# Index columns used by the tail series of row gathers in a graph-network kernel

A Trainium2 kernel in Tile, reviewed for correctness before it was run.

## The reference

~~~python
import numpy as np
import jax
import jax.numpy as jnp
def _softmax(x, axis=-1):
    return jax.nn.softmax(x, axis=axis)
def _gelu(x):
    return jax.nn.gelu(x, approximate=True)
def _silu(x):
    return jax.nn.silu(x)
def _sigmoid(x):
    return jax.nn.sigmoid(x)
def _layernorm(x, axis=-1, eps=1e-05):
    m = jnp.mean(x, axis=axis, keepdims=True)
    v = jnp.var(x, axis=axis, keepdims=True)
    return (x - m) / jnp.sqrt(v + eps)
def _scatter_add(tgt, idx, src, axis=0):
    return tgt.at[idx].add(src)
def _segment_sum(src, seg, n):
    return jax.ops.segment_sum(src, seg, n)
kernel_name = 'mk_gnn_resnorm_d1_gnn_r8_304728'
def setup_inputs(seed: int=0):
    np.random.seed(seed)
    _w = jnp.asarray
    def _rec_inputs():
        import jax
        import jax.numpy as jnp
        _gk = jax.random.key(seed)
        x = -0.000202 + 1 * jax.random.normal(jax.random.fold_in(_gk, 1), (12500, 64), jnp.float32)
        src = jax.random.randint(jax.random.fold_in(_gk, 2), (400000,), 0, 12500, jnp.int32)
        dst = jax.random.randint(jax.random.fold_in(_gk, 3), (400000,), 0, 12500, jnp.int32)
        _o = jnp.argsort(dst, stable=True)
        src = src[_o]
        dst = dst[_o]
        edge_attr_16 = 0.000196303 + 1.00016 * jax.random.normal(jax.random.fold_in(_gk, 11), (400000, 16), jnp.float32)
        return (x, src, dst, edge_attr_16)
    x, src, dst, edge_attr_16 = _rec_inputs()
    def _L0_gnn_setup():
        import jax, jax.numpy as jnp
        import numpy as np
        N_NODES = 12500
        N_EDGES = 200000
        HIDDEN = 64
        EDGE_DIM = 16
        key = jax.random.key(seed)
        ks = jax.random.split(key, 9)
        x = jax.random.normal(ks[0], (N_NODES, HIDDEN), dtype=jnp.float32)
        edge_index = jax.random.randint(ks[1], (2, N_EDGES), 0, N_NODES, dtype=jnp.int32)
        edge_attr = jax.random.normal(ks[2], (N_EDGES, EDGE_DIM), dtype=jnp.float32)
        s1 = 1.0 / np.sqrt(HIDDEN * 2 + EDGE_DIM)
        s2 = 1.0 / np.sqrt(HIDDEN)
        s3 = 1.0 / np.sqrt(HIDDEN * 2)
        W1 = jax.random.uniform(ks[3], (HIDDEN * 2 + EDGE_DIM, HIDDEN), jnp.float32, -s1, s1)
        b1 = jax.random.uniform(ks[4], (HIDDEN,), jnp.float32, -s1, s1)
        W2 = jax.random.uniform(ks[5], (HIDDEN, HIDDEN), jnp.float32, -s2, s2)
        b2 = jax.random.uniform(ks[6], (HIDDEN,), jnp.float32, -s2, s2)
        W3 = jax.random.uniform(ks[7], (HIDDEN * 2, HIDDEN), jnp.float32, -s3, s3)
        b3 = jax.random.uniform(ks[8], (HIDDEN,), jnp.float32, -s3, s3)
        return {'x': x, 'edge_index': edge_index, 'edge_attr': edge_attr, 'W1': W1, 'b1': b1, 'W2': W2, 'b2': b2, 'W3': W3, 'b3': b3}
    _L0_gnn_all = _L0_gnn_setup()
    _L0_gnn_in = {k: v for k, v in _L0_gnn_all.items() if k in ('W1', 'b1', 'W2', 'b2', 'W3', 'b3')}
    del _L0_gnn_all
    return {'x': x, 'src': src, 'dst': dst, 'edge_attr_16': edge_attr_16, 'L0_gnn_W1': _L0_gnn_in['W1'], 'L0_gnn_b1': _L0_gnn_in['b1'], 'L0_gnn_W2': _L0_gnn_in['W2'], 'L0_gnn_b2': _L0_gnn_in['b2'], 'L0_gnn_W3': _L0_gnn_in['W3'], 'L0_gnn_b3': _L0_gnn_in['b3']}
def reference(x, src, dst, edge_attr_16, L0_gnn_W1, L0_gnn_b1, L0_gnn_W2, L0_gnn_b2, L0_gnn_W3, L0_gnn_b3):
    import jax
    import jax.numpy as jnp
    def _L0_gnn_ref(x, edge_index, edge_attr, W1, b1, W2, b2, W3, b3):
        import jax, jax.numpy as jnp
        import numpy as np
        N_NODES = 12500
        N_EDGES = 200000
        HIDDEN = 64
        EDGE_DIM = 16
        src, dst = (edge_index[0], edge_index[1])
        m_in = jnp.concatenate([x[src], x[dst], edge_attr], axis=-1)
        h = jax.nn.silu(m_in @ W1 + b1)
        messages = jax.nn.silu(h @ W2 + b2)
        agg = jax.ops.segment_sum(messages, dst, num_segments=x.shape[0])
        node_in = jnp.concatenate([x, agg], axis=-1)
        return jax.nn.silu(node_in @ W3 + b3)
    edge_index = jnp.stack([src, dst])
    x = _layernorm(x + _L0_gnn_ref(x, edge_index, edge_attr_16, L0_gnn_W1, L0_gnn_b1, L0_gnn_W2, L0_gnn_b2, L0_gnn_W3, L0_gnn_b3), axis=-1)
    return x
_drawn_inputs = setup_inputs
def setup_inputs(seed=0):
    import zlib
    import numpy as np
    out = dict(_drawn_inputs(seed))
    spreads = {}
    factors = {}
    for name, (base, spread) in spreads.items():
        noise = np.random.default_rng([zlib.crc32(name.encode()), seed]).standard_normal(out[name].shape)
        drawn = base * np.exp(spread * noise) if base else spread * noise
        out[name] = jnp.asarray(drawn.astype(out[name].dtype))
    for name, factor in factors.items():
        out[name] = (out[name] * factor).astype(out[name].dtype)
    return out
~~~

## The kernel before

This version read memory that it had not written, or went out of bounds:

~~~text
RuntimeError: Attempt to read data for sbuf tensor sc_193197 (id: 2315) accessed memory that's potentially conflicting with
  - sc_145025 (line 104, id: 1762)
~~~

Parts that the change does not touch are left out, as marked.

~~~python
from contextlib import ExitStack
import concourse.bass as bass
import concourse.tile as tile
from concourse import mybir
from concourse.bass import ds
from concourse.masks import make_identity
from concourse._compat import with_exitstack
F32 = mybir.dt.float32
BF16 = mybir.dt.bfloat16
I32 = mybir.dt.int32
U8 = mybir.dt.uint8
AF = mybir.ActivationFunctionType
OP = mybir.AluOpType
AX = mybir.AxisListType
PSUM = bass.MemoryType.PSUM
DRAM = bass.MemoryType.DRAM
ENG = mybir.EngineType
P = 128
G = 4
CT = 24
OT = 8
S = 48
SCT = 240
AHEAD = 3
SECOND = 2
THIRD = 4
LAST = 6
RAW = 12
BEGIN = 6
TABLES = 7
ACOLS = (48, 32)
VCOLS = (32, 0, 32, 32)
ROWS = (256, 15)
VRATE = (27, 10)
LOADS = (16, 32)
XADDR = 16640
X2ADDR = XADDR + 50528
AADDR = X2ADDR + 50016
HALF = 6144
OVER = 304
TURN = 195
QUIET = 3
DRAIN = 8
LAG = CT * P // 32
AHEADS = 256
U = 125
NACC = 4
GAHEAD = 2
@with_exitstack
def kernel_body(
    ctx: ExitStack,
    tc: tile.TileContext,
    x: bass.AP,
    xt: bass.AP,
    xt2: bass.AP,
    src_c: bass.AP,
    src_row: bass.AP,
    src_pair: bass.AP,
    dst_c: bass.AP,
    dst_row: bass.AP,
    attr_t: bass.AP,
    attr_2: bass.AP,
    base: bass.AP,
    w1: bass.AP,
    b1: bass.AP,
    w2: bass.AP,
    b2: bass.AP,
    w3: bass.AP,
    b3: bass.AP,
    out: bass.AP,
    edges: int,
):
    nc = tc.nc
    N, D = x.shape
    const = ctx.enter_context(tc.tile_pool(name="const", bufs=1))
    dram = ctx.enter_context(tc.tile_pool(name="dram", bufs=1, space=DRAM))
    pa = dram.tile([N, D], F32, name="pa")
    badi = const.tile([1, 1], I32, name="badi")
    ident = const.tile([P, P], F32, name="ident")
    make_identity(nc, ident)
    identb = const.tile([P, P], BF16, name="identb")
# ... lines 82 to 86 left out
def windows(ctx, tc, ident, identb, badi, pa, x, xt, xt2, src_c, src_row, src_pair, dst_c, dst_row, attr_t, attr_2, base, w1, b1, w2, b2, w3, b3, out, edges):
    nc = tc.nc
    N, D = x.shape
    NP = xt.shape[1]
    A = attr_t.shape[0]
    TILES = edges // P
    NO = base.shape[1]
    STEP = CT * P * N // edges
    assert 2 * (S + A) == P and N + S <= NP
    E = 2 * S
    const = ctx.enter_context(tc.tile_pool(name="fconst", bufs=1))
    fast = ctx.enter_context(tc.tile_pool(name="fast", bufs=1))
    scp = ctx.enter_context(tc.tile_pool(name="scp", bufs=3))
    srcs = {}
    def sources(k, part=None):
        n = min(SCT, TILES - k * SCT)
        if k not in srcs:
            srcs[k] = scp.tile([P, SCT], I32, name="sc")
# ... lines 105 to 107 left out
    bi = fast.tile([1, NO], I32, name="bi")
    nc.sync.dma_start(bi, base)
    w1ab = const.tile([D, 2, D], F32, name="w1ab")
    nc.sync.dma_start(w1ab, w1[0:2 * D, :].rearrange("(s k) m -> k s m", k=D))
    dcp = ctx.enter_context(tc.tile_pool(name="dcp", bufs=2))
    dcs = {}
    def dests(k, part=None):
        n = min(SCT, TILES - k * SCT)
        if k not in dcs:
            dcs[k] = dcp.tile([P, SCT], I32, name="dc")
# ... lines 118 to 120 left out
    left = const.tile([1, 2, D], F32, name="left")
    nc.scalar.dma_start(left[:, 0, :], b2.rearrange("(o k) -> o k", o=1))
    nc.scalar.dma_start(left[:, 1, :], b3.rearrange("(o k) -> o k", o=1))
    w1d = const.tile([P, P], F32, name="w1d")
    nc.vector.memset(w1d, 0.0)
    w2d = const.tile([P, P], F32, name="w2d")
    nc.vector.memset(w2d, 0.0)
    w3s = const.tile([P, D], F32, name="w3s")
# ... lines 129 to 131 left out
    XC = 2048
    xs = fast.tile([P, NP], F32, name="xs")
    x2 = fast.tile([P, N], F32, name="x2")
# ... lines 135 to 145 left out
    w3x = const.tile([D, D], F32, name="w3x")
    b3r = const.tile([3, G, D], BF16, name="b3r")
    b2p = const.tile([3, 2, D], BF16, name="b2p")
    for s in range(3):
        part = const.tile([1, 2, D], BF16, name=f"part{s}")
# ... lines 151 to 154 left out
    b2r = const.tile([3, OT, D], BF16, name="b2r")
    one3 = const.tile([3, P], BF16, name="one3")
    nc.vector.memset(one3, 1.0)
    ones = const.tile([1, P], F32, name="ones")
    nc.vector.memset(ones, 1.0)
    onec = const.tile([P, 1], F32, name="onec")
    nc.vector.memset(onec, 1.0)
    zero = const.tile([P, 1], F32, name="zero")
    nc.vector.memset(zero, 0.0)
    mis = ctx.enter_context(tc.tile_pool(name="mis", bufs=2, space=PSUM))
    def table(c):
        n = min(8 * P, N - c)
        ps = mis.tile([P, 8, D], F32, name="mm")
# ... lines 168 to 179 left out
    NA = max(HALF + OVER, N - HALF + S)
    agg = fast.tile([P, NA], F32, name="agg")
    bf = fast.tile([1, NO], F32, name="bf")
    nc.vector.tensor_copy(bf, bi)
    rowi = fast.tile([P, S], I32, name="rowi")
    nc.gpsimd.iota(rowi, pattern=[[1, S]], base=0, channel_multiplier=0)
    coli = fast.tile([P, 1], I32, name="coli")
    nc.gpsimd.iota(coli, pattern=[[0, 1]], base=0, channel_multiplier=1)
    half = fast.tile([P, 2], I32, name="half")
    nc.vector.tensor_scalar(half[:, 0:1], coli, 1, None, op0=OP.arith_shift_right)
    nc.vector.tensor_scalar(half[:, 1:2], coli, 1, None, op0=OP.bitwise_and)
    colf = fast.tile([P, 2], F32, name="colf")
    nc.vector.tensor_copy(colf, half)
    mask = fast.tile([P, P], F32, name="mask")
# ... lines 194 to 196 left out
    wb = fast.tile([P, NO], F32, name="wb")
    wps = ctx.enter_context(tc.tile_pool(name="wps", bufs=1, space=PSUM))
    wrow = wps.tile([P, 512], F32, name="wrow")
    row = wrow[:, :S]
    nc.vector.tensor_copy(row, rowi)
    pb = mis.tile([P, NO], F32, name="mm")
# ... lines 203 to 225 left out
    w1bb = fast.tile([D + 1, 2, D], F32, name="w1bb")
# ... lines 227 to 229 left out
    for k in range(3):
        t = fast.tile([D + 1, 2 * S], F32, name=f"xr{k}")
# ... lines 232 to 234 left out
    for k in range(3):
        t = fast.tile([P, P], F32, name=f"xw{k}")
# ... lines 237 to 244 left out
    with tc.tile_pool(name="gat", bufs=AHEAD + 2) as gat, \
            tc.tile_pool(name="hot", bufs=2) as hot, \
            tc.tile_pool(name="ehp", bufs=THIRD + 3) as ehp, \
            tc.tile_pool(name="work", bufs=SECOND + 1) as work, \
            tc.tile_pool(name="msg", bufs=THIRD - SECOND + 1) as msg, \
            tc.tile_pool(name="ps1", bufs=2, space=PSUM) as ps1, \
            tc.tile_pool(name="ps2", bufs=1, space=PSUM) as ps2, \
            tc.tile_pool(name="psh", bufs=1, space=PSUM) as psh, \
            tc.tile_pool(name="psa", bufs=1, space=PSUM) as psa, \
            tc.tile_pool(name="cx", bufs=6) as cx, tc.tile_pool(name="cxi", bufs=6) as cxi, \
            tc.tile_pool(name="rx", bufs=2) as rx, tc.tile_pool(name="rxi", bufs=2) as rxi, \
            tc.tile_pool(name="nx", bufs=2) as nx, tc.tile_pool(name="nv", bufs=1) as nv:
        got, loaded, made = {}, {}, {}
        xb, x2b = xs.bitcast(U8), x2.bitcast(U8)
        start = fast.tile([1, 8], F32, name="start")
# ... lines 260 to 282 left out
        def columns(o, eng, part):
# ... lines 284 to 287 left out
            while lo < hi:
# ... lines 289 to 293 left out
                if key not in cols:
                    cols[key] = cx.tile([P, P], F32, name="cx")
                t = cols[key].bitcast(U8)
                _, regs = nc.values_load_multi_w_load_instructions(
                    indices[eng, j][0:1, e0:e0 + n], engines=(eng,), min_val=XADDR,
                    max_val=X2ADDR + 4 * (N - 1), skip_runtime_bounds_check_because="src names a node")
                def at(i, u, a):
                    return u[:, ds(regs[i].with_bounds(min_val=a, max_val=a + 4 * (N - 1)) - a, 4)]
                def word(i, u, a):
                    o = (regs[i] - a).with_bounds(min_val=0, max_val=4 * (N - 1), guaranteed_mod_val=0, out_of_modulus=4)
                    return u[:, ds(o, 4)].bitcast(F32)
                for i in range(n):
# ... lines 306 to 311 left out
                    else:
                        nc.vector.tensor_tensor(t[:, 4 * k:4 * k + 4], at(i, xb, XADDR), at(i + 4, x2b, X2ADDR), op=OP.max)
                lo += n
        rpairs = []
# ... lines 316 to 322 left out
        def rows(o):
            for n in range(rcount(o), rcount(o + 1)):
# ... lines 325 to 327 left out
                if e == 0:
                    single[rpairs[j]] = rx.tile([P, 2, D], F32, name="rx")
# ... lines 330 to 339 left out
        def rload(o):
            yes, j = rbegun(o)
            if yes:
                rindex[j] = rxi.tile([1, 2 * P], I32, name="rxi")
# ... lines 344 to 354 left out
        def index(o):
            for eng, j in begun(o):
                t = cxi.tile([1, 2 * P], I32, name="cxi")
# ... lines 358 to 367 left out
        sums = psa.tile([P, 4, S], F32, name="pg")
        def gather(o):
            c, t0, n, first, last = octs[o]
            ga = gat.tile([P, OT, D], F32, name="ga")
# ... lines 372 to 374 left out
            for i in range(n):
                if i // 2 < len(slots[o]) + (o in rpairs):
                    continue
                nc.gpsimd.indirect_dma_start(
                    out=ga[:, i, :], out_offset=None, in_=x if o < RAW else pa[:, :],
                    in_offset=bass.IndirectOffsetOnAxis(ap=sc[:, i:i + 1], axis=0))
            got[o] = ga
        def bases(eng, o):
            n = min(4, NO - o)
            at, least, most = (bi8, 0, 8 * (N - 1)) if eng == ENG.SP else (bi, AADDR, AADDR + 4 * (NA - S))
            _, regs = nc.values_load_multi_w_load_instructions(
                at[0:1, o:o + n], engines=(eng,), min_val=least, max_val=most,
                skip_runtime_bounds_check_because="dst names a node")
            for i in range(n):
# ... lines 389 to 395 left out
        def window_product(o):
            pw = mis.tile([P, P], F32, name="mm")
# ... lines 398 to 402 left out
        def load(c, o0=0, o1=CT // OT):
            if c not in loaded:
                loaded[c] = hot.tile([P, CT // 2 * P], F32, name="oh")
# ... lines 406 to 409 left out
        def compare_nodes(o):
            c, t0, n, first, last = octs[o]
            eh = ehp.tile([P, OT // 2, S, 2], F32, name="eh")
            rel = dcs[t0 // SCT].bitcast(F32)
            t0 = t0 % SCT
            def compare(i, k, s, w):
                at = t0 + 2 * i + s
                nc.vector.tensor_tensor(eh[:, i:i + k, :, s:s + w], row[:, None, :, None].to_broadcast([P, k, S, w]),
                                        rel[:, at:at + k * w].rearrange("p (i s) -> p i s", s=w)[:, :, None, :].to_broadcast([P, k, S, w]),
                                        op=OP.is_equal)
            k = n // 2
# ... lines 421 to 425 left out
        def turn(o):
            n = octs[o][2]
            eh = hots[o][0].bitcast(BF16).rearrange("p i s (t w) -> p i (s t) w", w=2)
            ph = psh.tile([P, OT // 2, P], F32, name="ph")
# ... lines 430 to 442 left out
        def first_layer(o):
# ... lines 444 to 448 left out
            p1 = ps1.tile([P, OT // 2, P], F32, name="p1")
            if o < RAW:
# ... lines 451 to 454 left out
                pt = mis.tile([P, OT // 2, P], F32, name="mm")
                for i in range(c, k):
                    nc.tensor.transpose(pt[:, i, :], ga[:, 2 * i:2 * i + 2, :].rearrange("p s d -> p (s d)"), ident)
                xg = msg.tile([P, OT // 2, P], F32, name="m")
# ... lines 459 to 462 left out
                for i in range(c, k):
                    g2 = single.pop(o) if o in rpairs and i == c else ga[:, 2 * i:2 * i + 2, :]
                    nc.tensor.matmul(p1[:, i, :], g2.rearrange("p s d -> p (s d)"), ident,
                                     is_transpose=True, start=(i == c), stop=False, skip_group_check=True)
                for i, eng in enumerate(slots[o]):
                    nc.tensor.matmul(p1[:, i, :], w1d, cols.pop((eng, o)), start=False, stop=False, skip_group_check=True)
                nc.tensor.matmul(p1[:, :k], xw[o % 3], oh, start=False, stop=True, skip_group_check=True)
            columns(o, ENG.Activation, 0)
            h = work.tile([P, OT // 2, P], F32, name="h")
            nc.scalar.activation(h[:, :k], p1[:, :k], AF.Silu)
            made[o] = h, eh
        def second_layer(o):
            c, t0, n, first, last = octs[o]
            n2 = n + n % 2
            k = n2 // 2
            h, eh = made.pop(o)
            p2 = ps2.tile([P, OT, D], F32, name="p2")
            nc.tensor.matmul(p2[:, :n2, :], one3, b2r[:, :n2, :], start=True, stop=False, skip_group_check=True)
            for i in range(k):
                nc.tensor.matmul(p2[:, 2 * i:2 * i + 2, :].rearrange("p s d -> p (s d)"), h[:, i, :], w2d,
                                 start=False, stop=(i == k - 1), skip_group_check=True)
            columns(o + 1, ENG.Activation, 1)
            m = msg.tile([P, OT, D], F32, name="m")
            nc.scalar.activation(m[:, :n2], p2[:, :n2], AF.Silu)
            made[o] = m, eh
        def add_up(o):
            c, t0, n, first, last = octs[o]
            m, eh = made.pop(o)
            pg = sums[:, o % 4, :]
            for i in range(n):
                s = i % 2
                nc.tensor.matmul(pg[s * D:(s + 1) * D, :], m[:, i, :], eh[:, i // 2, :, s],
                                 start=(i < 2), stop=(i >= n - 2), skip_group_check=True)
        def clear(a, b):
            nc.vector.memset(agg[:, a:b], 0.0)
        def add_window(o):
            if o == TURN:
                nc.vector.tensor_copy(agg[:, :OVER], agg[:, HALF:HALF + OVER])
                clear(HALF, NA)
            a = agg.bitcast(U8)[:, ds((winreg.pop((ENG.DVE, o)) - AADDR).with_bounds(min_val=0, max_val=4 * (NA - S), guaranteed_mod_val=0, out_of_modulus=4), 4 * S)].bitcast(F32)
            nc.vector.tensor_tensor(a, a, sums[:, o % 4, :], op=OP.add)
        groups = [(c, min(G * P, N - c)) for c in range(0, N, G * P)]
        assert HALF % (G * P) == 0 and N <= 2 * HALF + G * P
        NG = len(groups)
        RB = 5
        v = nv.tile([P, 2 * RB, G, D], F32, name="v")
        mv = nv.tile([P, NG * G, 2], F32, name="mv")
        rstd = nv.tile([P, NG * G], F32, name="rstd")
        eps = nv.tile([P, 1], F32, name="eps")
        LP = -(-TILES // SCT)
        nodes = {}
        def node_load(q):
            c, n = groups[q]
            xa = nx.tile([P, G, D], F32, name="xa")
            nc.sync.dma_start(xa[:n // G], x[c:c + n, :].rearrange("(p i) d -> p i d", i=G))
            nodes.setdefault(q, {})["xa"] = xa
        acc = wrow[:, 256:256 + G * D].rearrange("p (i d) -> p i d", i=G)
        def node_begin(q, acc):
            p = groups[q][1] // G
            assert p * G == groups[q][1]
            nodes.setdefault(q, {})["acc"] = acc
            nc.tensor.matmul(acc[:p], one3[:, :p], b3r, start=True, stop=False, skip_group_check=True)
        def node_x(q, i):
            c, n = groups[q]
            xv = xs[0:D, c:c + n].rearrange("k (p i) -> k i p", i=G)
            nc.tensor.matmul(nodes[q]["acc"][:n // G, i, :], xv[:, i], w3x, start=False, stop=False, skip_group_check=True)
        def node_sums(q, i):
            c, n = groups[q]
            a = c if c < HALF else c - HALF
            av = agg[:, a:a + n].rearrange("k (p i) -> k i p", i=G)
            nc.tensor.matmul(nodes[q]["acc"][:n // G, i, :], av[:, i], w3s, start=False, stop=(i == G - 1),
                             skip_group_check=True)
        def node_silu(q):
            p = groups[q][1] // G
            z = nx.tile([P, G, D], F32, name="z")
            nc.scalar.activation(z[:p], nodes[q]["acc"][:p], AF.Silu)
            nodes[q]["z"] = z
        def node_add(q):
            p = groups[q][1] // G
            of = nodes.pop(q)
            nc.vector.tensor_add(v[:p, q % (2 * RB)], of["xa"][:p], of["z"][:p])
        def node_stats(q, i):
            p = groups[q][1] // G
            st = nx.tile([P, 6], F32, name="st")
            nc.vector.bn_stats(st[:p], v[:p, q % (2 * RB), i, :])
            nc.vector.bn_aggr(mv[:p, q * G + i, :], st[:p])
        def root(q0, q1):
            nc.scalar.activation(rstd[:, q0 * G:q1 * G], mv[:, q0 * G:q1 * G, 1], AF.Sqrt, bias=eps)
        def inverse(q0, q1):
            nc.vector.reciprocal(rstd[:, q0 * G:q1 * G], rstd[:, q0 * G:q1 * G])
        def divide(q, i):
            p = groups[q][1] // G
            vi = v[:p, q % (2 * RB), i, :]
            j = q * G + i
            nc.vector.tensor_scalar(vi, vi, mv[:p, j, 0:1], rstd[:p, j:j + 1], op0=OP.subtract, op1=OP.mult)
        def store(q):
            c, n = groups[q]
            to, p = out[c:c + n, :].rearrange("(p i) d -> p i d", i=G), n // G
            for a, b in ((0, p // 16 * 16), (p // 16 * 16, p)):
                if b > a:
                    nc.sync.dma_start(to[a:b], v[a:b, q % (2 * RB)])
        due = [-(-(c + n + LAG) // STEP) for c, n in groups]
        NCH = octs[-1][0] + 1
        lead = {c: o for o, (c, t, n, first, last) in enumerate(octs) if first}
        todo = {}
        def later(o, f, *a):
            todo.setdefault(min(o, NO), []).append((f, a))
        early = sum(d < NCH for d in due)
        batches = [(q, min(q + RB, early - 1)) for q in range(0, early - 1, RB)]
        rest = early - 1
        for q in range(rest):
            o = lead[due[q]] + LAST - 1
            later(o - G, node_begin, q, acc)
            for i in range(G):
                later(o - G + i, node_x, q, i)
                later(o + i, node_sums, q, i)
                later(o + G + 1 + i, node_stats, q, i)
            later(o - 1, node_load, q)
            later(o + G, node_silu, q)
            if groups[q][0] < HALF:
                later(o + 2 * G, clear, max(groups[q][0], OVER), groups[q][0] + G * P)
            todo[o + G + 1].insert(0, (node_add, (q,)))
        for q0, q1 in batches:
            o = lead[due[q1 - 1]] + LAST + 2 * G
            dense = q1 == rest
            later(o, root, q0, q1)
            later(o + 1, inverse, q0, q1)
            for r in range(q1 - q0):
                for i in range(G):
                    later(o + 1 + (r if dense else G * r + i), divide, q0 + r, i)
                later(o + 1 + (r if dense else G * r + G), store, q0 + r)
        def limits():
            lag = xs[:, :-(-NO // (3 * S)) * 3 * S]
            for k in range(0, NO, 3 * S):
                nc.vector.tensor_scalar(lag[:, k:k + 3 * S].rearrange("p (c t) -> p c t", t=3), rowi[:, :, None].to_broadcast([P, S, 3]),
                                        float(STEP), float(STEP * (k // 3)), op0=OP.mult, op1=OP.add)
            lag = lag[:, :NO]
            nc.vector.tensor_tensor(lag, lag, wb, op=OP.subtract)
            lim = nv.tile([P, 4], F32, name="lim")
            nc.vector.tensor_reduce(lim[:, 0:1], lims[:, 0, :], AX.X, OP.min)
            nc.vector.tensor_reduce(lim[:, 1:2], lims[:, 1, :], AX.X, OP.max)
            nc.vector.tensor_reduce(lim[:, 2:3], lag, AX.X, OP.max)
            nc.vector.tensor_reduce(lim[:, 3:4], lag, AX.X, OP.min)
            bad = nv.tile([P, 4], F32, name="bad")
            nc.vector.tensor_scalar(bad[:, 3:4], lim[:, 3:4], float(-AHEADS), None, op0=OP.is_lt)
            nc.vector.tensor_scalar(bad[:, 0:1], lim[:, 0:1], 0.0, None, op0=OP.is_lt)
            nc.vector.tensor_scalar(bad[:, 1:2], lim[:, 1:2], float(S - 1), None, op0=OP.is_gt)
            nc.vector.tensor_scalar(bad[:, 2:3], lim[:, 2:3], float(LAG), None, op0=OP.is_gt)
            return bad
        def probe():
            at = srcs[(TILES - 1) // SCT]
            def series(k, to, frm, **kw):
                for i in range(6):
                    nc.gpsimd.indirect_dma_start(
                        out=to(i), out_offset=None, in_=frm,
                        in_offset=bass.IndirectOffsetOnAxis(ap=at[:k, i:i + 1], axis=0), **kw)
            more = gat.tile([P, OT, D], F32, name="ga")
            b16 = more.bitcast(BF16)
            flat = more.rearrange("p t d -> p (t d)")
            tab = pa[:, :]
            series(128, lambda i: more[:, i, :], tab)
            series(128, lambda i: more[:, i, :], tab, oob_is_err=False)
            series(128, lambda i: more[:, i, :], tab, bounds_check=N - 1, oob_is_err=False)
            series(128, lambda i: more[:, i, :], tab, bounds_check=N - 1)
            series(128, lambda i: b16[:, i, :], tab.bitcast(BF16))
            series(128, lambda i: more.bitcast(U8)[:, i, :], tab.bitcast(U8))
            for k in (127, 120, 112, 96, 80, 64):
                series(k, lambda i: more[:k, i, :], tab)
            series(128, lambda i: flat[:, 64 * i:64 * i + 128], tab.rearrange("(n t) d -> n (t d)", t=2), bounds_check=N // 2 - 1, oob_is_err=False)
            series(128, lambda i: flat[:, 64 * i:64 * i + 32], tab.rearrange("n (t d) -> (n t) d", t=2))
            series(128, lambda i: flat[:, 64 * i:64 * i + 16], tab.rearrange("n (t d) -> (n t) d", t=4))
        def verdict(bad):
            pc = mis.tile([1, 4], F32, name="mm")
            nc.tensor.matmul(pc, onec, bad, start=True, stop=True)
            bs = nv.tile([1, 1], F32, name="bs")
            nc.vector.tensor_reduce(bs, pc, AX.X, OP.add)
            nc.vector.tensor_copy(badi, bs)
        def times(lags):
            at = {}
            for o in range(NO):
                at.setdefault(o + lags.get(NO - 1 - o, lags[None]), []).append(o)
            return at
        seconds = times({None: SECOND, **{k: 1 for k in range(DRAIN)}})
        adds = times({None: THIRD, **{k: 2 for k in range(DRAIN)}})
        folds = times({None: LAST, **{k: 3 for k in range(DRAIN)}})
        assert DRAIN >= 7 and CT // OT == 3
        for o in range(min(AHEAD, NO)):
            gather(o)
        window_load(0)
        window_product(0)
        window_copy(0)
        load(0, 0, 1)
        load(0, 1, 3)
        window_load(1)
        window_load(2)
        relative(0, 0, CT)
        lims = nv.tile([P, 2, LP], F32, name="lims")
        tables = list(range(0, N, 8 * P))
        per = -(-len(tables) // TABLES)
        parts = list(range(0, NP, XC))
        with tc.manual_schedule(engines={ENG.PE, ENG.Activation, ENG.DVE, ENG.SP}):
            compare_nodes(0)
            compare_nodes(1)
            turn(0)
            turned(0)
            for o in range(NO + 2):
                if o == 0:
                    sources(0, slice(CT, SCT))
                    dests(0, slice(CT, SCT))
                for k in range(0, NA, XC)[3 * o - 3:3 * o] if o else []:
                    n = min(XC, NA - k)
                    nc.scalar.activation(agg[:, k:k + n], zero.to_broadcast([P, n]), AF.Copy)
                if o < 2:
                    for c in parts[2:5] if o == 0 else parts[5:]:
                        resident(c)
                if 2 <= o < 5:
                    for c in parts[3 * o - 6:3 * o - 3]:
                        resident2(c)
                if o == 3:
                    for s in range(2):
                        nc.scalar.dma_start(w3s[s * D:(s + 1) * D, :], w3[D:2 * D, :])
                    nc.scalar.dma_start(w3x, w3[0:D, :])
                    nc.vector.tensor_copy(b3r, b2p[:, 1:2, :].to_broadcast([3, G, D]))
                if o == RAW:
                    nc.vector.memset(mv, 1.0)
                    nc.vector.memset(eps, 1e-5)
                index(o + 3)
                rload(o + 3)
                if o % (SCT // OT) == 6 and (o // (SCT // OT) + 1) * SCT < TILES:
                    sources(o // (SCT // OT) + 1)
                ahead = o // (SCT // OT) + 1
                phase = o % (SCT // OT) if ahead * SCT < TILES else None
                if phase == 14:
                    dests(ahead)
                if o + AHEAD < NO:
                    gather(o + AHEAD)
                if o + 3 < NO and octs[o + 3][3]:
                    load(octs[o + 3][0])
                if o + 3 < NO:
                    window_load(o + 3)
                if o + 1 < NO:
                    turn(o + 1)
                if o + 1 < NO - 1:
                    window_product(o + 1)
                for b in range(0, NO, 4):
                    if o == b + (4 if b < NO - DRAIN else 2):
                        bases(ENG.DVE, b)
                for q in folds.get(o, []) if o != NO else []:
                    add_window(q)
                if o == 1:
                    relative(0, CT, SCT)
                for k in range(3 * o - 3, 3 * o) if 1 <= o < 6 else []:
                    if k < 2 * len(parts):
                        c = parts[k // 2]
                        t, w = (x2[:D], N) if k % 2 else (xs[D:], NP)
                        nc.vector.memset(t[:, c:min(c + XC, w)], 0.0)
                if o + 2 < NO:
                    compare_nodes(o + 2)
                columns(o, ENG.DVE, 0)
                def behind():
                    for q in adds.get(o, []):
                        add_up(q)
                    for q in seconds.get(o, []):
                        second_layer(q)
                if o == NO - 1:
                    assert NG == rest + 2 and groups[rest][0] + groups[rest][1] + LAG <= (NO - 4) // (CT // OT) * STEP
                    behind()
                    for q in folds[NO]:
                        add_window(q)
                    for i in range(G):
                        node_sums(rest, i)
                    node_silu(rest)
                    node_add(rest)
                    for i in range(G):
                        node_stats(rest, i)
                    bad = limits()
                    probe()
                if o < NO:
                    first_layer(o)
                for f, a in todo.get(o, []) if o < NO else []:
                    if f is node_silu:
                        f(*a)
                if o == 0:
                    nc.vector.tensor_copy(b2r, b2p[:, 0:1, :].to_broadcast([3, OT, D]))
                if o + 1 < NO:
                    if o + 1 < NO - 1:
                        window_copy(o + 1)
                    if o + 1 == NO - 2:
                        window_product(o + 2)
                        window_copy(o + 2)
                    columns(o, ENG.DVE, 1)
                    turned(o + 1)
                    columns(o, ENG.DVE, 2)
                columns(o, ENG.DVE, 3)
                if phase == 20:
                    relative(ahead, 0, min(SCT, TILES - ahead * SCT))
                for i in range(2):
                    if phase == 22 + 2 * i:
                        limit(ahead, i)
                    if o == 10 + 2 * i:
                        limit(0, i)
                if o >= 1:
                    for c in tables[(o - 1) * per:o * per]:
                        table(c)
                if o != NO - 1:
                    behind()
                for f, a in todo.get(o, []) if o < NO else []:
                    if f in (node_begin, node_x, node_sums):
                        f(*a)
                address(o + 2)
                raddress(o + 2)
# ... lines 774 to 781 left out
                if o in (NO - 4, NO - 3):
                    q = rest + (o == NO - 3)
                    node_begin(q, acc if q == rest else mis.tile([P, G, D], F32, name="mm"))
# ... lines 785 to 808 left out
def general(ctx, tc, ident, x, xt, src_c, dst_c, dst_row, attr_t, w1, b1, w2, b2, w3, b3, out, edges):
    nc = tc.nc
    N, D = x.shape
    A = attr_t.shape[0]
    turns = edges // (U * P)
    assert turns * U * P == edges
    ROWS = N + P
    dram = ctx.enter_context(tc.tile_pool(name="gdram", bufs=1, space=DRAM))
    const = ctx.enter_context(tc.tile_pool(name="gconst", bufs=1))
    pa = dram.tile([N, D], F32, name="gpa")
    pb = dram.tile([N, D], F32, name="gpb")
    accs = [dram.tile([ROWS, D], F32, name=f"acc{k}") for k in range(NACC)]
    w1ab = const.tile([D, 2, D], F32, name="gw1ab")
    nc.sync.dma_start(w1ab, w1[0:2 * D, :].rearrange("(s k) m -> k s m", k=D))
    w1c = const.tile([A, D], F32, name="w1c")
    nc.sync.dma_start(w1c, w1[2 * D:2 * D + A, :])
    b1c = const.tile([D, 1], F32, name="b1c")
    nc.sync.dma_start(b1c, b1.rearrange("(k o) -> k o", o=1))
    w2b = const.tile([D + 1, D], F32, name="w2b")
    nc.sync.dma_start(w2b[0:D, :], w2)
    nc.sync.dma_start(w2b[D:D + 1, :], b2.rearrange("(o k) -> o k", o=1))
    w3x = const.tile([D, D], F32, name="gw3x")
    nc.sync.dma_start(w3x, w3[0:D, :])
    w3b = const.tile([D + 1, D], F32, name="w3b")
    nc.sync.dma_start(w3b[0:D, :], w3[D:2 * D, :])
    nc.sync.dma_start(w3b[D:D + 1, :], b3.rearrange("(o k) -> o k", o=1))
    before = const.tile([P, P], F32, name="before")
    col = const.tile([P, P], I32, name="col")
    nc.gpsimd.iota(col, pattern=[[1, P]], base=0, channel_multiplier=-1)
    nc.vector.tensor_scalar(before, col, 0.0, None, op0=OP.is_lt)
    spare = const.tile([P, 1], F32, name="spare")
    sparei = const.tile([P, 1], I32, name="sparei")
# ... lines 841 to 843 left out
    for k in range(3):
        h = const.tile([D + 1, G * P], F32, name=f"ht{k}")
# ... lines 846 to 850 left out
    with tc.tile_pool(name="gpre", bufs=3) as pre, tc.tile_pool(name="zero", bufs=1) as zp, \
            tc.tile_pool(name="gpre_ps", bufs=4, space=PSUM) as pps:
        width = ROWS * D // P
        assert width * P == ROWS * D
        zero = zp.tile([P, width], F32, name="zero")
        nc.gpsimd.memset(zero, 0.0)
        for a in accs:
            nc.scalar.dma_start(bass.AP(tensor=a.tensor, offset=a.offset, ap=[[width, P], [1, width]]), zero)
        for c, n in node_groups:
            xc = pre.tile([D, G * P], F32, name="gxc")
            nc.sync.dma_start(xc[:, :n], xt[:, c:c + n])
            ps = pps.tile([P, G, 2 * D], F32, name="gps")
            t = pre.tile([P, G, 2 * D], F32, name="gt")
# ... lines 864 to 871 left out
    with tc.tile_pool(name="turn", bufs=1) as turn, tc.tile_pool(name="ggat", bufs=GAHEAD + 2) as gat, \
            tc.tile_pool(name="gwork", bufs=2) as work, tc.tile_pool(name="sums", bufs=3) as sums, \
            tc.tile_pool(name="gps1", bufs=2, space=PSUM) as ps1, \
            tc.tile_pool(name="gps2", bufs=2, space=PSUM) as ps2, \
            tc.tile_pool(name="gps3", bufs=2, space=PSUM) as ps3:
        with tc.For_i(0, turns, 1) as it:
            si = turn.tile([P, U], I32, name="si")
            nc.sync.dma_start(si, src_c[:, ds(it * U, U)])
            di = turn.tile([P, U], I32, name="di")
            nc.sync.dma_start(di, dst_c[:, ds(it * U, U)])
            df = turn.tile([P, U], F32, name="df")
            nc.vector.tensor_copy(df, di)
            off = turn.tile([P, U], F32, name="goff")
            nc.vector.tensor_scalar(off, df, spare, -1.0, op0=OP.subtract, op1=OP.mult)
            got, done = {}, {}
            def gather(g):
                t0, n = groups[g]
                ga = gat.tile([P, G, D], F32, name="gga")
                gb = gat.tile([P, G, D], F32, name="gb")
                for i in range(n):
                    for o, table, ix in ((ga, pa, si), (gb, pb, di)):
                        nc.gpsimd.indirect_dma_start(
                            out=o[:, i, :], out_offset=None, in_=table[:, :],
                            in_offset=bass.IndirectOffsetOnAxis(ap=ix[:, t0 + i:t0 + i + 1], axis=0))
                at = gat.tile([A, G * P], F32, name="at")
                e = it * (U * P) + t0 * P
                nc.sync.dma_start(at[:, :n * P], attr_t[:, ds(e, n * P)])
                dr = gat.tile([P, G * P], I32, name="gdr")
                nc.sync.dma_start(dr[:, :n * P], dst_row[:, ds(e, n * P)].to_broadcast([P, n * P]))
                got[g] = ga, gb, at, dr
            def compute(g):
                t0, n = groups[g]
                ga, gb, at, dr = got.pop(g)
                w = n * P
                same = work.tile([P, G, P], F32, name="same")
                nc.vector.tensor_tensor(same[:, :n], dr.rearrange("p (g e) -> p g e", g=G)[:, :n],
                                        df[:, t0:t0 + n, None].to_broadcast([P, n, P]), op=OP.is_equal)
                earlier = work.tile([P, G, P], F32, name="earlier")
                nc.vector.tensor_tensor(earlier[:, :n], same[:, :n],
                                        before[:, None, :].to_broadcast([P, n, P]), op=OP.mult)
                cnt = work.tile([P, G], F32, name="cnt")
                nc.vector.tensor_reduce(cnt[:, :n], earlier[:, :n], AX.X, OP.add)
                move = work.tile([P, G], F32, name="move")
                nc.vector.scalar_tensor_tensor(move[:, :n], cnt[:, :n], 0.0, off[:, t0:t0 + n],
                                               op0=OP.is_gt, op1=OP.mult)
                ix = sums.tile([P, G], I32, name="ix")
                nc.vector.tensor_tensor(ix[:, :n], move[:, :n], df[:, t0:t0 + n], op=OP.add)
                p1 = ps1.tile([D, G * P], F32, name="gp1")
                nc.tensor.matmul(p1[:, :w], w1c, at[:, :w], start=True, stop=False, skip_group_check=True)
                for i in range(n):
                    c = slice(i * P, (i + 1) * P)
# ... lines 923 to 927 left out
                p2 = ps2.tile([P, G, D], F32, name="gp2")
                for i in range(n):
                    nc.tensor.matmul(p2[:, i, :], h[:, i * P:(i + 1) * P], w2b, start=True, stop=True)
                m = work.tile([P, G, D], F32, name="gm")
                nc.scalar.activation(m[:, :n], p2[:, :n], AF.Silu)
                p3 = ps3.tile([P, G, D], F32, name="p3")
                for i in range(n):
                    nc.tensor.matmul(p3[:, i, :], same[:, i, :], m[:, i, :], start=True, stop=True)
                s = sums.tile([P, G, D], F32, name="s")
                nc.scalar.copy(s[:, :n], p3[:, :n])
                done[g] = s, ix
            def scatter(g):
                t0, n = groups[g]
                s, ix = done.pop(g)
                for i in range(n):
                    nc.gpsimd.indirect_dma_start(
                        out=accs[(t0 + i) % NACC][:, :],
                        out_offset=bass.IndirectOffsetOnAxis(ap=ix[:, i:i + 1], axis=0),
                        in_=s[:, i, :], in_offset=None, compute_op=OP.add)
            for g in range(min(GAHEAD, len(groups))):
                gather(g)
# ... lines 949 to 955 left out
    with tc.tile_pool(name="ld", bufs=3) as ld, tc.tile_pool(name="nw", bufs=3) as nw, \
            tc.tile_pool(name="np1", bufs=3, space=PSUM) as np1, \
            tc.tile_pool(name="np2", bufs=3, space=PSUM) as np2:
        NG = len(node_groups)
        v = const.tile([P, NG, G, D], F32, name="gv")
        mv = const.tile([P, NG * G, 2], F32, name="gmv")
        nc.vector.memset(mv, 1.0)
        for k, (c, n) in enumerate(node_groups):
            xc = ld.tile([D, G * P], F32, name="gxn")
            nc.sync.dma_start(xc[:, :n], xt[:, c:c + n])
            pt = np1.tile([D, G * P], F32, name="pt")
            po = np2.tile([P, G, D], F32, name="gpo")
            h = ht[k % len(ht)]
            for i, p in tiles(c, n):
                r = slice(c + i * P, c + i * P + p)
                parts = []
                for q in range(NACC):
                    a = ld.tile([P, D], F32, name=f"a{q}")
# ... lines 974 to 982 left out
                z = nw.tile([P, D], F32, name="gz")
# ... lines 984 to 986 left out
                st = nw.tile([P, 6], F32, name="gst")
                nc.vector.bn_stats(st[:p], v[:p, k, i, :])
                nc.vector.bn_aggr(mv[:p, k * G + i, :], st[:p])
        rstd = const.tile([P, NG * G], F32, name="grstd")
        eps = const.tile([P, 1], F32, name="geps")
# ... lines 992 to 1000 left out
def kernel(x, src, dst, edge_attr_16, L0_gnn_W1, L0_gnn_b1, L0_gnn_W2, L0_gnn_b2, L0_gnn_W3, L0_gnn_b3):
# ... lines 1002 to 1015 left out
    arrays = {
        "x": x,
        "xt": np.concatenate([x, np.zeros((P, d), x.dtype)]).T,
        "xt2": np.repeat(np.concatenate([x, np.zeros((P, d), x.dtype)]).T, 2, axis=1),
        "src_c": np.asarray(src).reshape(tiles, P).T,
        "src_row": np.asarray(src)[None],
# ... lines 1022 to 1031 left out
    args = [nc.dram_tensor(k, v.shape, mybir.dt.from_np(v.dtype), kind="ExternalInput").ap() for k, v in arrays.items()]
    args.append(nc.dram_tensor("out_0", (n, d), F32, kind="ExternalOutput").ap())
# ... lines 1034 to 1038 left out
~~~

## The change

Near the end of the windowed path the kernel issues fifteen series of six indirect gathers from the `pa` table into a spare `ga` tile. They vary dtype, partition count, row width and bounds checking so that the forms can be compared in a trace. The change makes each series cycle through the first four index columns of the last source-index tile, so every gather takes its offsets from loaded indices. The node outputs are computed as before.

~~~diff
--- before.py
+++ after.py
@@ -614,9 +614,9 @@
             def series(k, to, frm, **kw):
                 for i in range(6):
                     nc.gpsimd.indirect_dma_start(
                         out=to(i), out_offset=None, in_=frm,
-                        in_offset=bass.IndirectOffsetOnAxis(ap=at[:k, i:i + 1], axis=0), **kw)
+                        in_offset=bass.IndirectOffsetOnAxis(ap=at[:k, i % 4:i % 4 + 1], axis=0), **kw)
             more = gat.tile([P, OT, D], F32, name="ga")
             b16 = more.bitcast(BF16)
             flat = more.rearrange("p t d -> p (t d)")
             tab = pa[:, :]
~~~

## The check

The check is the build for the chip, then a run in the instruction-level simulator with its race detector on. The run must end, and the outputs must be finite and agree with the reference within bounds. The ways it can end:

A. it passes
B. a data race: two accesses to the same memory (SBUF, PSUM or DRAM) that nothing orders, a PSUM bank conflict among them
C. a semaphore race: a wait that different increments can meet, or an increment or clear that is not ordered with a wait and can change what the wait sees
D. deadlock or hang: instructions wait on each other for ever, whether the build finds the cycle, the simulator stops, or the run times out
E. NaN or inf turns up in an output or on the way
F. wrong values: finite, but they differ from the reference by more than the check allows
G. a read of memory that was never written or still holds another tile's data, or an access out of bounds
H. the build refuses the kernel: no space, an operand or instruction that the hardware rules do not allow, or a check of the builder such as low-precision accumulation
I. the chip stops the program with an error

## The review, before the run

**The reported read.** `probe` takes `at = srcs[(TILES - 1) // SCT]`. With 400000 edges, `TILES` is 3125 and 3124 // 240 = 13. `sources(13)` covers `n = min(SCT, TILES - k * SCT)` = 3125 - 3120 = 5 columns. The old loop read columns 0 to 5. Column 5 was never loaded in that tile, and its slot in `scp` (`bufs=3`) had belonged to an earlier `sc` tile, which matches the message. `i % 4` gives 0, 1, 2, 3, 0, 1, all inside the five loaded columns. The smaller series use `at[:k]` with k from 64 to 127, a subset of the same rows. Closed.

**Is tile 13 loaded in time and still held?** `sources` runs at `o % 30 == 6`, so tile 13 is requested at o = 366. There are 130 × 3 + 1 = 391 octs, and the probe runs at o = 390. No tile 14 is requested. The last oct starts at 3120 with n = 5, so its ordinary gathers use the same tile. Closed.

**Destination slot.** `more` is a sixth `ga` against `gat` with `AHEAD + 2` = 5 slots. At o = 390 the five most recent tiles belong to octs 386 to 390. `more` therefore waits for oct 386, whose `first_layer` has already been issued. `first_layer(390)` does not depend on `more`, so there is no cycle.

**Write after write on `more`.** All ninety gathers write this one tile, and `flat[:, 64 * i:64 * i + 128]` overlaps its neighbour. Queue order alone does not order DMA writes, as the Trainium skill's page "DMA: Bandwidth & Descriptors" says. Here all views derive from one tracked tile, so the waits are generated. Nobody reads `more`, so skipped rows leave no uninitialised read.

**Bounds of destination and source.**
- `flat` has 512 columns. The widest slice ends at 320 + 128 = 448.
- `b16` and the byte view are 128 and 256 elements wide per row, matching `tab.bitcast(BF16)` and `tab.bitcast(U8)`.
- The paired view has 6250 rows. Indices reach 12499, but `bounds_check=N // 2 - 1, oob_is_err=False` skips those above 6249.
- The split views have 25000 and 50000 rows, so every node index fits.
- The forms checked with `N - 1` fit exactly.

**Source contents.** `pa` is filled by `table(c)` in the early trips (`TABLES = 7`). Main gathers read it from `RAW` = 12 onward, long before the probe. No later write to `pa` appears in the code shown.

**Values.** `more` feeds no arithmetic. `limits`, `verdict`, the last folds and the stores have their own tiles. The numerics of `out` are unchanged.

**Build.** The previous version reached a simulated read with all fifteen forms already emitted. The change only alters a column start, so no new operand form is introduced.

**Least trusted place.** `series(128, lambda i: b16[:, i, :], tab.bitcast(BF16))` reads fp32 values as bf16 pairs. The low half of an fp32 word is nearly random mantissa, and an all-ones bf16 exponent appears about once in 256. Each such gather moves 128 × 64 = 8192 low halves, so about 32 look like NaN or inf. They are never used. A same-dtype copy should move them as bits, but a finiteness check applied to DMA data would stop here. The old version stopped in the first series, at i = 5, so this form, the out-of-range skip and the odd partition counts have not been executed. This remains the main reason for doubt.

Chances: A 0.67, B 0.03, C 0.01, D 0.02, E 0.13, F 0.02, G 0.08, H 0.03, I 0.01.

Forecast: A

## The result

The version produced NaN or inf.

~~~text
NonfiniteError: pa_60 has 35 nan elements, 0.213623046875% of the runs that the gather moves
~~~

## The repair

A later version passed the same check. Against the failing version:

~~~diff
--- before.py
+++ after.py
@@ -611,26 +611,24 @@
             return bad
         def probe():
             at = srcs[(TILES - 1) // SCT]
             def series(k, to, frm, **kw):
                 for i in range(6):
                     nc.gpsimd.indirect_dma_start(
                         out=to(i), out_offset=None, in_=frm,
                         in_offset=bass.IndirectOffsetOnAxis(ap=at[:k, i % 4:i % 4 + 1], axis=0), **kw)
             more = gat.tile([P, OT, D], F32, name="ga")
-            b16 = more.bitcast(BF16)
             flat = more.rearrange("p t d -> p (t d)")
             tab = pa[:, :]
             series(128, lambda i: more[:, i, :], tab)
             series(128, lambda i: more[:, i, :], tab, oob_is_err=False)
             series(128, lambda i: more[:, i, :], tab, bounds_check=N - 1, oob_is_err=False)
             series(128, lambda i: more[:, i, :], tab, bounds_check=N - 1)
-            series(128, lambda i: b16[:, i, :], tab.bitcast(BF16))
             series(128, lambda i: more.bitcast(U8)[:, i, :], tab.bitcast(U8))
             for k in (127, 120, 112, 96, 80, 64):
                 series(k, lambda i: more[:k, i, :], tab)
             series(128, lambda i: flat[:, 64 * i:64 * i + 128], tab.rearrange("(n t) d -> n (t d)", t=2), bounds_check=N // 2 - 1, oob_is_err=False)
             series(128, lambda i: flat[:, 64 * i:64 * i + 32], tab.rearrange("n (t d) -> (n t) d", t=2))
             series(128, lambda i: flat[:, 64 * i:64 * i + 16], tab.rearrange("n (t d) -> (n t) d", t=4))
         def verdict(bad):
             pc = mis.tile([1, 4], F32, name="mm")
             nc.tensor.matmul(pc, onec, bad, start=True, stop=True)
~~~

## Which parts matter

Each of these was run through the same check:

- only the part of the repair at lines 627 to 627 (from `series(128, lambda i: b16[:, i, :], tab.bitcast(BF16))`) of the failing version: passed the check

## Why

The fault is one series in `probe`, `series(128, lambda i: b16[:, i, :], tab.bitcast(BF16))`. `pa` is declared as `pa = dram.tile([N, D], F32, name="pa")`, so its bytes are fp32 words. `tab.bitcast(BF16)` names each word as two bf16 elements, and the simulator judges what a gather moves in the dtype that the access names.

The message gives the count. 35 elements at 0.213623046875% is exactly 35 / 16384. A row of `pa` has 64 fp32 words, which are 128 bf16 elements. One gather of the series takes 128 rows, and 128 × 128 = 16384. So the message counts one gather.

Half of those elements, 8192, are upper halves of fp32 words. They carry the word's own sign and exponent, so for a finite word they are not NaN. The other 8192 are lower halves, which are only mantissa bits. Read as bf16, bits 14 to 7 become an exponent and bits 6 to 0 a mantissa. If those bits are close to random, an element is NaN with probability 1/256 × 127/128, and 8192 × that is about 31.75. The tool reports 35, well within the scatter. The chance that such a gather has none is about e^-32.

The paired series, with `"(n t) d -> n (t d)"`, also has rows of 128 elements, but they are fp32. It stays in the repaired version, which passes, so it is not the source.

The column edit did not create the series; the version before has it too. There, every series at i = 5 read the unloaded sixth column. In code order the first series reaches that read before the bf16 series starts. `i % 4` removed that stop and let the run go on. This order is an inference, as the earlier message does not name the gather.

The repair deletes two lines. The run with only the deletion of the `series(128, lambda i: b16...` line passed, so that line alone decides. Deleting `b16 = more.bitcast(BF16)` only removes a name that nothing uses any more.

The deletion takes away the transfer that the tool objected to and drops one form from the probe. No result is corrected, because none is shown to be wrong: `more` is written by the probe's gathers and no later line shown reads it. The fp32 gathers from the same table remain and pass, and so does the byte form, since uint8 has no NaN. This supports reading the table's fp32 contents as finite.

The evidence does not settle which of the six bf16 gathers raised the message. It does not show the bit patterns. Moving the same 256 bytes per row under an integer 2-byte dtype is not run.

## On a chip

Nothing in the code shown says that it would do harm on a chip: both sides of the gather are bf16, so no cast is asked for, and no line shown reads `more` afterwards. The Trainium skill's page "DMA: Bandwidth & Descriptors" gives plain memory copy as the default operation and ties a cast to differing source and destination dtypes. No run on a chip is shown.

## The review in hindsight

The review named the cause but chose another letter. Under its least trusted place it quoted the failing line, explained the lower halves and estimated "about 32" bad elements in a gather, where the tool counted 35. It also inferred that this series had not been executed in the earlier version. It then gave E 0.13 and forecast A.

What went wrong is the weight. "They are never used. A same-dtype copy should move them as bits" closes a doubt about the values in `out`, and the numerics paragraph rests on the same ground. It does not close case E, which covers NaN or inf on the way as well as in an output. The same sentence of the review went on to say that a finiteness check applied to DMA data would stop here, yet the chances gave that 0.13 with no line to support so low a figure.

Its own arithmetic left no middle ground. With about 32 expected per gather and six gathers, NaN in the moved data was practically certain as soon as the series ran. The open question for this series was whether the simulator judges moved data in the dtype of the access, and no printed code settles that.

The rest held up. The five loaded columns, the slot of `more`, and the bounds of the row views were worked out with numbers, and the repaired version passes with all but the bf16 form in place.

## What to carry to other kernels

When fp32 data whose low mantissa bits are close to random is named through a bf16 view, even if just to copy it, expect about one lower half in 256 to read as NaN or inf, and expect that this simulator may stop at a gather that moves it. Check whether the data is finite in the dtype that the access names, not only whether a result depends on it. When a change removes an early stop, review every later operation that the earlier run may not have reached as if it were new.
